# Deeper down-projection lag in the MoE phase and an earlier decay, transpose and convolution schedule in the Mamba phase

A Trainium2 kernel in raw Bass, reviewed for correctness before it was run.

## The reference

~~~python
import numpy as np
import jax
import jax.numpy as jnp
def _softmax(x, axis=-1):
    return jax.nn.softmax(x, axis=axis)
def _gelu(x):
    return jax.nn.gelu(x, approximate=True)
def _silu(x):
    return jax.nn.silu(x)
def _sigmoid(x):
    return jax.nn.sigmoid(x)
def _layernorm(x, axis=-1, eps=1e-05):
    m = jnp.mean(x, axis=axis, keepdims=True)
    v = jnp.var(x, axis=axis, keepdims=True)
    return (x - m) / jnp.sqrt(v + eps)
def _scatter_add(tgt, idx, src, axis=0):
    return tgt.at[idx].add(src)
def _segment_sum(src, seg, n):
    return jax.ops.segment_sum(src, seg, n)
kernel_name = 'mk_macaron_d1_jaxref_r8_f62fdc'
def setup_inputs(seed: int=0):
    np.random.seed(seed)
    _w = jnp.asarray
    def _L0_attn_setup():
        import jax, jax.numpy as jnp
        import numpy as np
        import math
        D_MODEL = 128
        D_STATE = 16
        D_CONV = 4
        EXPAND = 2
        D_INNER = EXPAND * D_MODEL
        D_HALF = D_INNER // 2
        DT_RANK = math.ceil(D_MODEL / 16)
        BATCH = 4
        SEQLEN = 128
        def _dwconv_same(x, K, b):
            k = K.shape[-1]
            y = jax.lax.conv_general_dilated(x, K, window_strides=(1,), padding=[((k - 1) // 2, k // 2)], dimension_numbers=('NCH', 'OIH', 'NCH'), feature_group_count=x.shape[1])
            return y + b[None, :, None]
        def _selective_scan(u, delta, A, Bm, Cm, Dp):
            dA = jnp.exp(jnp.einsum('bdl,dn->lbdn', delta, A))
            dBu = jnp.einsum('bdl,bnl,bdl->lbdn', delta, Bm, u)
            Ct = jnp.transpose(Cm, (2, 0, 1))
            h0 = jnp.zeros(dA.shape[1:], dA.dtype)
            def step(h, inp):
                dA_t, dBu_t, C_t = inp
                h = dA_t * h + dBu_t
                return (h, jnp.einsum('bdn,bn->bd', h, C_t))
            _, ys = jax.lax.scan(step, h0, (dA, dBu, Ct))
            y = jnp.transpose(ys, (1, 2, 0))
            return y + u * Dp[None, :, None]
        key = jax.random.key(seed)
        ks = jax.random.split(key, 10)
        def s(k, shape, scale):
            return jax.random.normal(k, shape, jnp.float32) * scale
        hidden_states = jax.random.normal(ks[0], (BATCH, SEQLEN, D_MODEL), jnp.float32)
        W_in = s(ks[1], (D_MODEL, D_INNER), D_MODEL ** (-0.5))
        W_xproj = s(ks[2], (D_HALF, DT_RANK + 2 * D_STATE), D_HALF ** (-0.5))
        dt_init_std = DT_RANK ** (-0.5)
        W_dt = jax.random.uniform(ks[3], (DT_RANK, D_HALF), jnp.float32, -dt_init_std, dt_init_std)
        dt = jnp.exp(jax.random.uniform(ks[4], (D_HALF,), jnp.float32, math.log(0.001), math.log(0.1)))
        dt = jnp.clip(dt, 0.0001, None)
        b_dt = dt + jnp.log(-jnp.expm1(-dt))
        A_log = jnp.log(jnp.tile(jnp.arange(1, D_STATE + 1, dtype=jnp.float32)[None, :], (D_HALF, 1)))
        D = jnp.ones((D_HALF,), jnp.float32)
        W_out = s(ks[5], (D_INNER, D_MODEL), D_INNER ** (-0.5))
        K_x = s(ks[6], (D_HALF, 1, D_CONV), 0.3)
        b_x = jnp.zeros((D_HALF,), jnp.float32)
        K_z = s(ks[7], (D_HALF, 1, D_CONV), 0.3)
        b_z = jnp.zeros((D_HALF,), jnp.float32)
        return dict(hidden_states=hidden_states, W_in=W_in, W_xproj=W_xproj, W_dt=W_dt, b_dt=b_dt, A_log=A_log, D=D, W_out=W_out, K_x=K_x, b_x=b_x, K_z=K_z, b_z=b_z)
    _L0_attn_in = _L0_attn_setup()
    def _L0_ffn_setup():
        import jax, jax.numpy as jnp
        import numpy as np
        B, S, D = (1, 256, 128)
        E, F = (16, 128)
        NG, TKG, K = (4, 2, 4)
        NSH = 2
        SCALE = 2.5
        STD = 0.02
        EPG = E // NG
        def _route(x_flat, router_w, bias):
            logits = x_flat.astype(jnp.float32) @ router_w.T
            scores = jax.nn.sigmoid(logits)
            s = scores + bias[None, :]
            sg = s.reshape(-1, NG, EPG)
            group_score = jax.lax.top_k(sg, 2)[0].sum(-1)
            gidx = jax.lax.top_k(group_score, TKG)[1]
            gmask = jnp.sum(jax.nn.one_hot(gidx, NG, dtype=jnp.float32), axis=1) > 0
            emask = jnp.repeat(gmask, EPG, axis=1)
            masked = jnp.where(emask, s, -1.0)
            topk_idx = jax.lax.top_k(masked, K)[1]
            tw = jnp.take_along_axis(scores, topk_idx, axis=1)
            tw = tw / (tw.sum(-1, keepdims=True) + 1e-20)
            tw = tw * SCALE
            return (topk_idx, tw)
        key = jax.random.key(seed)
        ks = jax.random.split(key, 8)
        return {'hidden_states': jax.random.normal(ks[0], (B, S, D), jnp.float32), 'router_w': jax.random.normal(ks[1], (E, D), jnp.float32) * STD, 'bias': jnp.zeros((E,), jnp.float32), 'gate_w': jax.random.normal(ks[2], (E, D, F), jnp.float32) * STD, 'up_w': jax.random.normal(ks[3], (E, D, F), jnp.float32) * STD, 'down_w': jax.random.normal(ks[4], (E, F, D), jnp.float32) * STD, 'sh_gate_w': jax.random.normal(ks[5], (D, NSH * F), jnp.float32) * STD, 'sh_up_w': jax.random.normal(ks[6], (D, NSH * F), jnp.float32) * STD, 'sh_down_w': jax.random.normal(ks[7], (NSH * F, D), jnp.float32) * STD}
    _L0_ffn_in = _L0_ffn_setup()
    _d = {'L0_attn_hidden_states': _L0_attn_in['hidden_states'], 'L0_attn_W_in': _L0_attn_in['W_in'], 'L0_attn_W_xproj': _L0_attn_in['W_xproj'], 'L0_attn_W_dt': _L0_attn_in['W_dt'], 'L0_attn_b_dt': _L0_attn_in['b_dt'], 'L0_attn_A_log': _L0_attn_in['A_log'], 'L0_attn_D': _L0_attn_in['D'], 'L0_attn_W_out': _L0_attn_in['W_out'], 'L0_attn_K_x': _L0_attn_in['K_x'], 'L0_attn_b_x': _L0_attn_in['b_x'], 'L0_attn_K_z': _L0_attn_in['K_z'], 'L0_attn_b_z': _L0_attn_in['b_z'], 'L0_ffn_router_w': _L0_ffn_in['router_w'], 'L0_ffn_bias': _L0_ffn_in['bias'], 'L0_ffn_gate_w': _L0_ffn_in['gate_w'], 'L0_ffn_up_w': _L0_ffn_in['up_w'], 'L0_ffn_down_w': _L0_ffn_in['down_w'], 'L0_ffn_sh_gate_w': _L0_ffn_in['sh_gate_w'], 'L0_ffn_sh_up_w': _L0_ffn_in['sh_up_w'], 'L0_ffn_sh_down_w': _L0_ffn_in['sh_down_w']}
    _x0 = _d['L0_attn_hidden_states']
    _d['L0_attn_hidden_states'] = jax.random.normal(jax.random.fold_in(jax.random.key(seed), 1), (8, 512, 128), dtype=_x0.dtype)
    del _x0
    return _d
def reference(L0_attn_hidden_states, L0_attn_W_in, L0_attn_W_xproj, L0_attn_W_dt, L0_attn_b_dt, L0_attn_A_log, L0_attn_D, L0_attn_W_out, L0_attn_K_x, L0_attn_b_x, L0_attn_K_z, L0_attn_b_z, L0_ffn_router_w, L0_ffn_bias, L0_ffn_gate_w, L0_ffn_up_w, L0_ffn_down_w, L0_ffn_sh_gate_w, L0_ffn_sh_up_w, L0_ffn_sh_down_w):
    def _L0_attn_ref(hidden_states, W_in, W_xproj, W_dt, b_dt, A_log, D, W_out, K_x, b_x, K_z, b_z):
        import jax, jax.numpy as jnp
        import numpy as np
        import math
        D_MODEL = 128
        D_STATE = 16
        D_CONV = 4
        EXPAND = 2
        D_INNER = EXPAND * D_MODEL
        D_HALF = D_INNER // 2
        DT_RANK = math.ceil(D_MODEL / 16)
        BATCH = 4
        SEQLEN = 128
        def _dwconv_same(x, K, b):
            k = K.shape[-1]
            y = jax.lax.conv_general_dilated(x, K, window_strides=(1,), padding=[((k - 1) // 2, k // 2)], dimension_numbers=('NCH', 'OIH', 'NCH'), feature_group_count=x.shape[1])
            return y + b[None, :, None]
        def _selective_scan(u, delta, A, Bm, Cm, Dp):
            dA = jnp.exp(jnp.einsum('bdl,dn->lbdn', delta, A))
            dBu = jnp.einsum('bdl,bnl,bdl->lbdn', delta, Bm, u)
            Ct = jnp.transpose(Cm, (2, 0, 1))
            h0 = jnp.zeros(dA.shape[1:], dA.dtype)
            def step(h, inp):
                dA_t, dBu_t, C_t = inp
                h = dA_t * h + dBu_t
                return (h, jnp.einsum('bdn,bn->bd', h, C_t))
            _, ys = jax.lax.scan(step, h0, (dA, dBu, Ct))
            y = jnp.transpose(ys, (1, 2, 0))
            return y + u * Dp[None, :, None]
        xz = jnp.transpose(hidden_states @ W_in, (0, 2, 1))
        x, z = jnp.split(xz, 2, axis=1)
        A = -jnp.exp(A_log)
        x = jax.nn.gelu(_dwconv_same(x, K_x, b_x), approximate=False)
        z = jax.nn.gelu(_dwconv_same(z, K_z, b_z), approximate=False)
        x_dbl = jnp.einsum('bdl,de->ble', x, W_xproj)
        dt, Bm, Cm = jnp.split(x_dbl, [DT_RANK, DT_RANK + D_STATE], axis=-1)
        dt = jnp.transpose(dt @ W_dt, (0, 2, 1))
        Bm = jnp.transpose(Bm, (0, 2, 1))
        Cm = jnp.transpose(Cm, (0, 2, 1))
        delta = jax.nn.softplus(dt + b_dt[None, :, None])
        y = _selective_scan(x, delta, A, Bm, Cm, D)
        y = jnp.transpose(jnp.concatenate([y, z], axis=1), (0, 2, 1))
        return y @ W_out
    def _L0_ffn_ref(hidden_states, router_w, bias, gate_w, up_w, down_w, sh_gate_w, sh_up_w, sh_down_w):
        import jax, jax.numpy as jnp
        import numpy as np
        B, S, D = (1, 256, 128)
        E, F = (16, 128)
        NG, TKG, K = (4, 2, 4)
        NSH = 2
        SCALE = 2.5
        STD = 0.02
        EPG = E // NG
        def _route(x_flat, router_w, bias):
            logits = x_flat.astype(jnp.float32) @ router_w.T
            scores = jax.nn.sigmoid(logits)
            s = scores + bias[None, :]
            sg = s.reshape(-1, NG, EPG)
            group_score = jax.lax.top_k(sg, 2)[0].sum(-1)
            gidx = jax.lax.top_k(group_score, TKG)[1]
            gmask = jnp.sum(jax.nn.one_hot(gidx, NG, dtype=jnp.float32), axis=1) > 0
            emask = jnp.repeat(gmask, EPG, axis=1)
            masked = jnp.where(emask, s, -1.0)
            topk_idx = jax.lax.top_k(masked, K)[1]
            tw = jnp.take_along_axis(scores, topk_idx, axis=1)
            tw = tw / (tw.sum(-1, keepdims=True) + 1e-20)
            tw = tw * SCALE
            return (topk_idx, tw)
        x = hidden_states.reshape(-1, D)
        topk_idx, tw = _route(x, router_w, bias)
        combine = (jax.nn.one_hot(topk_idx, E, dtype=tw.dtype) * tw[..., None]).sum(1)
        h = jnp.einsum('td,edf->etf', x, gate_w)
        u = jnp.einsum('td,edf->etf', x, up_w)
        y = jnp.einsum('etf,efd->etd', jax.nn.silu(h) * u, down_w)
        routed = jnp.einsum('etd,te->td', y, combine)
        sh = jax.nn.silu(x @ sh_gate_w) * (x @ sh_up_w) @ sh_down_w
        return (routed + sh).reshape(hidden_states.shape)
    x = L0_attn_hidden_states
    x = x + 0.5 * _L0_ffn_ref(_layernorm(x, axis=-1), L0_ffn_router_w, L0_ffn_bias, L0_ffn_gate_w, L0_ffn_up_w, L0_ffn_down_w, L0_ffn_sh_gate_w, L0_ffn_sh_up_w, L0_ffn_sh_down_w)
    x = x + _L0_attn_ref(_layernorm(x, axis=-1), L0_attn_W_in, L0_attn_W_xproj, L0_attn_W_dt, L0_attn_b_dt, L0_attn_A_log, L0_attn_D, L0_attn_W_out, L0_attn_K_x, L0_attn_b_x, L0_attn_K_z, L0_attn_b_z)
    x = x + 0.5 * _L0_ffn_ref(_layernorm(x, axis=-1), L0_ffn_router_w, L0_ffn_bias, L0_ffn_gate_w, L0_ffn_up_w, L0_ffn_down_w, L0_ffn_sh_gate_w, L0_ffn_sh_up_w, L0_ffn_sh_down_w)
    return x
_drawn_inputs = setup_inputs
def setup_inputs(seed=0):
    import zlib
    import numpy as np
    out = dict(_drawn_inputs(seed))
    spreads = {'L0_attn_D': (1.0, 0.2),
     'L0_attn_b_x': (0.0, 0.1),
     'L0_attn_b_z': (0.0, 0.1),
     'L0_ffn_bias': (0.0, 0.8)}
    factors = {'L0_attn_W_xproj': 4.737,
     'L0_attn_W_dt': 8.0,
     'L0_attn_b_dt': 8.0,
     'L0_attn_A_log': 8.0,
     'L0_ffn_router_w': 8.0,
     'L0_ffn_gate_w': 8.0,
     'L0_ffn_up_w': 8.0,
     'L0_ffn_down_w': 8.0,
     'L0_ffn_sh_gate_w': 7.472,
     'L0_ffn_sh_up_w': 7.369,
     'L0_ffn_sh_down_w': 7.382}
    for name, (base, spread) in spreads.items():
        noise = np.random.default_rng([zlib.crc32(name.encode()), seed]).standard_normal(out[name].shape)
        drawn = base * np.exp(spread * noise) if base else spread * noise
        out[name] = jnp.asarray(drawn.astype(out[name].dtype))
    for name, factor in factors.items():
        out[name] = (out[name] * factor).astype(out[name].dtype)
    return out
~~~

## The kernel before

This version passed the check below.

Parts that the change does not touch are left out, as marked.

~~~python
import numpy as np
import concourse.bass as bass
from concourse import mybir
from contextlib import ExitStack
FP32 = mybir.dt.float32
F32R = mybir.dt.float32r
BF16 = mybir.dt.bfloat16
ALU = mybir.AluOpType
ACT = mybir.ActivationFunctionType
AX = mybir.AxisListType
P = 128
D = 128
BATCH, SEQ = 8, 512
TT = SEQ // P
E, NSH = 16, 2
NE = E + NSH
GROUPS, TOP_EXPERTS, TOP_GROUPS = 4, 4, 2
EPG = E // GROUPS
ROUTE_SCALE = 2.5
NS, RANK, TAPS = 16, 8, 4
EPS = 1e-5
LAG = 2
PARTS = 3
PAIRS = NS // 2
ARTANH = (2.000000007920744, 0.6666631469061967, 0.4002490989378386, 0.2796060834260729, 0.2817830977129628)
LN_STEPS = 2 * TT + 1
class Steps:
    def __init__(self, eng, sem, base):
        self.eng, self.sem, self.base, self.n = eng, sem, base, 0
    def do(self, ins):
        ins.then_inc(self.sem, 1)
# ... lines 32 to 34 left out
    def settle_apart(self):
        self.settle()
        self.eng.sem_inc(self.sem, 1)
        self.n += 1
def program(nc, x_in, w_in, w_xproj, w_dt, b_dt, a_log, d_skip, w_out, k_x, b_x, k_z, b_z,
            router_w, route_bias, gate_w, up_w, down_w, sh_gate_w, sh_up_w, sh_down_w, out):
    ctx = ExitStack()
    with ctx:
        def sb(name, shape, dt=FP32):
            return ctx.enter_context(nc.sbuf_tensor(name, shape, dt))
        def sem(name):
            return ctx.enter_context(nc.semaphore(name))
        x_sb = sb("x_sb", [P, BATCH + 2, TT, D])
        ident = sb("ident", [P, P])
        ident_bf = sb("ident_bf", [P, P], BF16)
        w_hi = sb("w_hi", [P, NE, 3, P], F32R)
        w_lo = sb("w_lo", [P, NE, 3, P], F32R)
        stage = sb("stage", [P, NE, 3, P])
        xn = sb("xn", [P, TT, D])
        stats = sb("stats", [P, TT, 6])
# ... lines 55 to 58 left out
        bank = [ctx.enter_context(nc.psum_tensor(f"bank{n}", [P, 2, SEQ], FP32)) for n in range(4)]
# ... lines 60 to 63 left out
        same_tile = sb("same_tile", [P, TT, E])
        xt = sb("xt", [P, SEQ])
        x_hi = sb("x_hi", [P, SEQ], F32R)
        x_lo = sb("x_lo", [P, SEQ], F32R)
        sg = sb("sg", [P, 2, SEQ])
        act = sb("act", [P, 2, SEQ])
        act_hi = sb("act_hi", [P, 3, SEQ], F32R)
        act_lo = sb("act_lo", [P, 3, SEQ], F32R)
        out_t = sb("out_t", [P, SEQ])
        c_t = sb("c_t", [P, SEQ], BF16)
        c_parts = sb("c_parts", [P, TT, P], BF16)
        th = sb("th", [P, TT, E])
        score = sb("score", [P, TT, E])
# ... lines 77 to 120 left out
        SMALL_LOADS = TT + 11
        def load_expert(eng, q):
            if q < NSH:
                cols = slice(q * P, (q + 1) * P)
                srcs = (sh_gate_w[:, cols], sh_up_w[:, cols], sh_down_w[cols, :])
            else:
                srcs = (gate_w[q - NSH], up_w[q - NSH], down_w[q - NSH])
            for n, src in enumerate(srcs):
                eng.dma_start(stage[:, q, n, :], src).then_inc(ld_w[q], 16)
        with nc.Block() as block:
            @block.sync
            def _(sp):
                sp.dma_start(x_sb[:, 1], x_in[0].rearrange("(t p) d -> p t d", p=P)).then_inc(ld_x, 16)
                sp.dma_start(router_sb[:, :], router_w).then_inc(ld_m, 16)
                for q in range(0, NE, 2):
                    load_expert(sp, q)
                for b in range(1, BATCH):
                    sp.dma_start(x_sb[:, b + 1], x_in[b].rearrange("(t p) d -> p t d", p=P)).then_inc(ld_xr, 16)
                sp.wait_ge(ld_xr, 16 * (BATCH - 1))
            @block.scalar
            def _(act_e):
                for q in range(1, NE, 2):
                    load_expert(act_e, q)
                for q in range(NE):
                    act_e.wait_ge(ld_w[q], 48)
                    nc.scalar.activation(w_hi[:, q], stage[:, q], ACT.Copy).then_inc(c_hi, 1)
# ... lines 147 to 182 left out
                                                     fill=1.0, base=-part * E, pattern=[[-1, E], [0, P]],
                                                     channel_multiplier=1))
                    steps.do(nc.gpsimd.affine_select(out=sel_n[:], in_=sel_n[:], compare_op=ALU.not_equal,
                                                     fill=1.0, base=-part * 2 * NS,
                                                     pattern=[[-1, 2 * NS], [0, P]], channel_multiplier=1))
                    steps.settle()
            @block.vector
            def _(dve):
                zero = Steps(dve, c_zero, 0)
                for m in (x_sb[:, 0], x_sb[:, BATCH + 1], c_parts[:], act_hi[:, 1:3].bitcast(FP32),
                          act_lo[:, 1:3].bitcast(FP32), x_pad[:, 0:1], x_pad[:, SEQ + 1:SEQ + TAPS - 1],
                          bc_parts[0][:], bc_parts[1][:], u[1][:], z[1][:], y_sb[:]):
                    zero.do(nc.vector.memset(m, 0.0))
                zero.do(nc.vector.memset(same_tile[:], 1.0))
                zero.settle()
                zero.do(nc.vector.memset(same_tile[:, :, 0:1], 0.0))
                for q in range(NE):
                    dve.wait_ge(c_hi, q + 1)
                    nc.vector.tensor_tensor(w_lo[:, q], stage[:, q], w_hi[:, q].bitcast(FP32),
                                            ALU.subtract).then_inc(c_lo, 1)
                dve.wait_ge(ld_b, 16 * SMALL_LOADS)
                for h in range(2):
                    for k in range(TAPS):
                        nc.vector.tensor_tensor(w_tap[:, h, k, :], w_in_sb[:, h, :], taps_row[:, h, :, k],
                                                ALU.mult).then_inc(m_dve, 1)
# ... lines 208 to 220 left out
        moe_phase(nc, ctx, "f2", moe, out)
def norm_stats(nc, steps, x_sb, slot, stats, mean_var, var_eps, ready):
    for t in range(TT):
        steps.do(nc.vector.bn_stats(stats[:, t, :], x_sb[:, slot, t, :]))
    steps.settle_apart()
    for t in range(TT):
        steps.do(nc.vector.bn_aggr(mean_var[:, t, :], stats[:, t, :]))
    steps.settle()
    nc.vector.tensor_scalar(var_eps[:, :], mean_var[:, :, 1], EPS, None, ALU.add).then_inc(ready, 1)
def norm_apply(nc, x_sb, slot, xn, mean_var, rstd, done):
    for t in range(TT):
        nc.vector.tensor_scalar(xn[:, t, :], x_sb[:, slot, t, :], mean_var[:, t, 0:1], rstd[:, t:t + 1],
                                ALU.subtract, ALU.mult).then_inc(done, 1)
def moe_phase(nc, ctx, tag, m, out):
    (x_sb, ident, ident_bf, w_hi, w_lo, xn, stats, mean_var, var_eps, rstd, minus_half, bank, router_sb,
     bias_sb, sel_e, before, same_tile, xt, x_hi, x_lo, sg, act, act_hi, act_lo, out_t, c_t, c_parts, th,
     score, biased, pair_sum, g_score, g_ge, g_gt, g_rank, g_in, masked, top8, above, tied, n_above, tie_at,
     picked, total, comb, rest) = (m[n] for n in (
         "x_sb ident ident_bf w_hi w_lo xn stats mean_var var_eps rstd minus_half bank router_sb bias_sb "
         "sel_e before same_tile xt x_hi x_lo sg act act_hi act_lo out_t c_t c_parts th score biased "
         "pair_sum g_score g_ge g_gt g_rank g_in masked top8 above tied n_above tie_at picked total comb "
         "rest").split())
# ... lines 243 to 245 left out
    def sem(name):
        return ctx.enter_context(nc.semaphore(f"{tag}_{name}"))
# ... lines 248 to 251 left out
    hi_ready = sem("hi_ready")
    lo_ready = sem("lo_ready")
    down_done = sem("down_done")
    acc_read, ot_ready, x_added = sem("acc_read"), sem("ot_ready"), sem("x_added")
    var_ready, rstd_ready, xn_ready = sem("var_ready"), sem("rstd_ready"), sem("xn_ready")
    xt_ready, xt_copied, logits_ready, tanh_ready = (
        sem("xt_ready"), sem("xt_copied"), sem("logits_ready"), sem("tanh_ready"))
    parts_ready, ct_ready, ct_copied, x_split = (
        sem("parts_ready"), sem("ct_ready"), sem("ct_copied"), sem("x_split"))
    norm_step, route_step, stored = sem("norm_step"), sem("route_step"), sem("stored")
    ROUTE_STEPS = 34
    with nc.Block() as block:
        @block.sync
        def _(sp):
            if out is not None:
                rows = out.rearrange("b (t p) d -> b p t d", p=P)
                with sp.Fori(0, BATCH) as i:
                    sp.wait_ge(x_added, i + 2)
                    sp.dma_start(rows[i], x_sb[:, i + 1]).then_inc(stored, 16)
                sp.wait_ge(stored, 16 * BATCH)
        @block.gpsimd
        def _(pool):
# ... lines 274 to 276 left out
            norm_root(0)
            with pool.Fori(0, BATCH) as i:
                for k in range(NE):
                    if k == 4:
                        norm_root(i + 1)
                    g = i * NE + k
                    pool.wait_ge(hi_ready, g + 1)
                    nc.gpsimd.tensor_tensor(act_lo[:, k % 3], act[:, k % 2], act_hi[:, k % 3].bitcast(FP32),
                                            ALU.subtract).then_inc(lo_ready, 1)
        @block.scalar
        def _(ae):
            nc.scalar.preload_act_table_set("silu_and_others")
            def copy_xt(r):
                ae.wait_ge(xt_ready, r + 1)
                nc.scalar.activation(xt[:, :], misc, ACT.Copy).then_inc(xt_copied, 1)
            def tanh(r):
                ae.wait_ge(logits_ready, r + 1)
                nc.scalar.activation(th[:].rearrange("p t e -> p (t e)"), misc[:, 0:TT * E], ACT.Tanh,
                                     scale=0.5).then_inc(tanh_ready, 1)
# ... lines 296 to 299 left out
            with ae.Fori(0, BATCH) as i:
                for k in range(NE):
                    g = i * NE + k
                    if k == 0:
                        ae.wait_ge(ct_ready, i + 1)
                        nc.scalar.activation(c_t[:, :], misc_bf[:, 0:SEQ], ACT.Copy).then_inc(ct_copied, 1)
                    ae.wait_ge(h_ready, g + 1)
                    ae.wait_ge(act_ready, g + 1)
                    nc.scalar.activation(sg[:, k % 2], h_bank[:, k % 2], ACT.Silu).then_inc(sg_ready, 1)
                    for j in ([k - 1] if k else []) + ([k] if k == NE - 1 else []):
                        ae.wait_ge(act_ready, i * NE + j + 3)
                        ae.wait_ge(down_done, i * NE + j + 1)
                        nc.scalar.activation(act_hi[:, j % 3], act[:, j % 2], ACT.Copy).then_inc(hi_ready, 1)
                    if k == 2:
                        ae.wait_ge(down_done, i * NE + 3)
                        read_acc(i)
                    if k == 7:
                        ae.wait_ge(x_split, 2 * i + 2)
                        copy_xt(i + 1)
                    if k == 8:
                        tanh(i + 1)
            ae.wait_ge(down_done, BATCH * NE + 3)
            ae.wait_ge(ot_ready, BATCH)
            read_acc(BATCH)
        @block.vector
        def _(dve):
            dve.sem_inc(sg_ready, 2)
            dve.sem_inc(w_done, 2)
            dve.sem_inc(act_ready, 2)
            dve.sem_inc(lo_ready, 2)
            dve.sem_inc(down_done, 1)
            def stats_of(r, slot):
                steps = Steps(dve, norm_step, r * LN_STEPS)
                norm_stats(nc, steps, x_sb, slot, stats, mean_var, var_eps, var_ready)
            def apply_to(r, slot):
                dve.wait_ge(rstd_ready, r + 1)
                norm_apply(nc, x_sb, slot, xn, mean_var, rstd, xn_ready)
            def route(r, first=False):
                s = Steps(dve, route_step, r * ROUTE_STEPS)
# ... lines 339 to 412 left out
                if not first:
                    dve.wait_ge(ct_ready, r)
                s.do(nc.vector.tensor_copy(c_parts[:, :, 0:E], comb[:]))
                s.settle()
                s.do(nc.vector.tensor_tensor(rest[:], comb[:], c_parts[:, :, 0:E], ALU.subtract))
                s.settle()
                s.do(nc.vector.tensor_copy(c_parts[:, :, E:2 * E], rest[:]))
                s.settle()
                nc.vector.tensor_tensor(c_parts[:, :, 2 * E:3 * E], rest[:], c_parts[:, :, E:2 * E],
                                        ALU.subtract).then_inc(parts_ready, 1)
                assert s.n == ROUTE_STEPS, s.n
                yield
            def split_x(r):
                dve.wait_ge(xt_copied, r + 1)
                nc.vector.tensor_copy(x_hi[:, :], xt[:, :]).then_inc(x_split, 1)
                dve.wait_ge(x_split, 2 * r + 1)
                nc.vector.tensor_tensor(x_lo[:, :], xt[:, :], x_hi[:, :].bitcast(FP32),
                                        ALU.subtract).then_inc(x_split, 1)
            def add_rows(i):
                dve.wait_ge(ot_ready, i + 1)
                nc.vector.tensor_tensor(x_sb[:, i], x_sb[:, i], misc.rearrange("p (t d) -> p t d", t=TT),
                                        ALU.add).then_inc(x_added, 1)
            stats_of(0, 1)
            apply_to(0, 1)
# ... lines 437 to 439 left out
            with dve.Fori(0, BATCH) as i:
                routing = route(i + 1)
                for k in range(NE):
                    g = i * NE + k
                    dve.wait_ge(sg_ready, g + 3)
                    if k >= NSH:
                        r = i * E + (k - NSH)
                        dve.wait_ge(cb_ready, r + 1)
                        nc.vector.tensor_tensor(sg[:, k % 2], sg[:, k % 2], c_bank[:, k % 2],
                                                ALU.mult).then_inc(w_done, 1)
                    dve.wait_ge(u_ready, g + 1)
                    if k == NE - 1:
                        split_x(i + 1)
                    if k >= NSH:
                        dve.wait_ge(w_done, r + 3)
                    dve.wait_ge(lo_ready, g + 1)
                    nc.vector.tensor_tensor(act[:, k % 2], sg[:, k % 2], u_bank[:, k % 2],
                                            ALU.mult).then_inc(act_ready, 1)
                    if k == 3:
                        stats_of(i + 1, i + 2)
                    if k == 4:
                        add_rows(i)
                    if k == 5:
                        dve.wait_ge(xt_ready, i + 1)
                        apply_to(i + 1, i + 2)
                    if 9 <= k <= 14:
                        next(routing)
            add_rows(BATCH)
            dve.wait_ge(x_added, BATCH + 1)
        @block.tensor
        def _(pe):
            def transpose_xn(r):
# ... lines 472 to 475 left out
            def logits(r):
                pe.wait_ge(xt_copied, r + 1)
                for t in range(TT):
                    last = nc.tensor.matmul(misc[:, t * E:(t + 1) * E], xt[:, t * P:(t + 1) * P],
                                            router_sb[:, :], start=True, stop=True)
                last.then_inc(logits_ready, 1)
            def transpose_parts(r):
                pe.wait_ge(tanh_ready, r + 1)
                pe.wait_ge(parts_ready, r + 1)
                for t in range(TT):
                    last = nc.tensor.transpose(misc_bf[:, t * P:(t + 1) * P], c_parts[:, t, :], ident_bf[:, :])
                last.then_inc(ct_ready, 1)
            def down(i, k):
                j = k % NE
                pe.wait_ge(lo_ready, i * NE + k + 3)
                if k == 0:
                    pe.wait_ge(acc_read, i + 1)
                dt = w_hi[:, j, 2, :], w_lo[:, j, 2, :]
                first, last = j == 0, j == NE - 1
                nc.tensor.matmul(acc, dt[0], act_hi[:, j % 3], start=first, stop=False, skip_group_check=True)
                nc.tensor.matmul(acc, dt[1], act_hi[:, j % 3], start=False, stop=False, skip_group_check=True)
                nc.tensor.matmul(acc, dt[0], act_lo[:, j % 3], start=False, stop=last,
                                 skip_group_check=True).then_inc(down_done, 1)
            def transpose_out(i):
                pe.wait_ge(acc_read, i + 1)
# ... lines 501 to 508 left out
            logits(0)
            nc.tensor.matmul(acc, w_hi[:, 0, 2, :], act_hi[:, 1], start=True, stop=True)
            transpose_parts(0)
            with pe.Fori(0, BATCH) as i:
                for k in range(NE):
                    g = i * NE + k
                    if k < LAG:
                        down(i, k - LAG)
                    if k == 0:
                        pe.wait_ge(x_split, 2 * i + 2)
# ... lines 519 to 521 left out
                    product(u_bank[:, k % 2], 1, k).then_inc(u_ready, 1)
                    if k >= NSH:
                        r = i * E + (k - NSH)
                        pe.wait_ge(ct_copied, i + 1)
                        pe.wait_ge(w_done, r + 1)
                        nc.tensor.matmul(c_bank[:, k % 2], sel_e[:, k - NSH, :], c_t[:, :], start=True,
                                         stop=True).then_inc(cb_ready, 1)
                    if k >= LAG:
                        down(i, k - LAG)
                    if k == 3:
                        pe.wait_ge(ct_copied, i + 1)
                        transpose_out(i)
                    if k == 6:
                        pe.wait_ge(x_added, i + 1)
                        transpose_xn(i + 1)
                    if k == 8:
                        logits(i + 1)
                    if k == NE - 1:
                        transpose_parts(i + 1)
            pe.wait_ge(ct_ready, BATCH + 1)
            for k in range(-LAG, 0):
                down(BATCH, k)
            transpose_out(BATCH)
def mamba_phase(nc, ctx, m):
    (x_sb, ident, xn, stats, mean_var, var_eps, rstd, minus_half, bank, w_tap, w_xp, w_delta, w_out_sb,
     b_x_sb, b_z_sb, b_dt_sb, d_sb, a_neg, sel_n, x_pad, u, z, delta, du, bc_parts, y_sb, stage) = (
        m[n] for n in (
            "x_sb ident xn stats mean_var var_eps rstd minus_half bank w_tap w_xp w_delta w_out_sb b_x_sb "
            "b_z_sb b_dt_sb d_sb a_neg sel_n x_pad u z delta du bc_parts y_sb stage").split())
    b_bank, c_bank = bank[0], bank[1]
    y_acc, misc = bank[2][:, 0, :], bank[2][:, 1, :]
# ... lines 553 to 555 left out
    def place(*shape):
        n = int(np.prod(shape))
        at[0] += n
        v = room[:, at[0] - n:at[0]]
        return v.rearrange("p (a s l) -> p a s l", a=shape[0], s=shape[1]) if len(shape) == 3 else (
            v.rearrange("p (s l) -> p s l", s=shape[0]) if len(shape) == 2 else v)
    decay = place(2, 2, SEQ)
    state_in = place(2, SEQ)
    state = place(2, SEQ)
    state_c = place(2, 2, SEQ)
    soft_abs, soft_relu, soft_e, soft_t = m["sg"][:, 0], m["sg"][:, 1], m["act"][:, 0], m["act"][:, 1]
    soft_q, rest, second = m["out_t"][:, :], m["xt"][:, :], m["c_t"][:, :]
    assert at[0] <= NE * 3 * P
    def sem(name):
        return ctx.enter_context(nc.semaphore(f"mb_{name}"))
    var_ready, rstd_ready, xn_ready, norm_step = (
        sem("var_ready"), sem("rstd_ready"), sem("xn_ready"), sem("norm_step"))
    xt_ready, xt_copied, conv_ready, gated = sem("xt_ready"), sem("xt_copied"), sem("conv_ready"), sem("gated")
    bc_ready, dt_ready = sem("bc_ready"), sem("dt_ready")
    first_part, rest_ready, second_part, parts_ready = (
        sem("first_part"), sem("rest_ready"), sem("second_part"), sem("parts_ready"))
    soft_act, soft_dve, du_ready = sem("soft_act"), sem("soft_dve"), sem("du_ready")
    b_ready, c_ready, decay_ready = sem("b_ready"), sem("c_ready"), sem("decay_ready")
    in_done = sem("in_done")
    scan_done = sem("scan_done")
    mul_done = sem("mul_done")
    sum_done = sem("sum_done")
    out_ready = sem("out_ready")
    y_ready, x_added, zeroed = sem("y_ready"), sem("x_added"), sem("zeroed")
    ACT_SOFT, DVE_SOFT = 3, 10
    with nc.Block() as block:
        @block.gpsimd
        def _(pool):
            with pool.Fori(0, BATCH + 1) as r:
                pool.wait_ge(var_ready, r + 1)
                nc.gpsimd.tensor_tensor(rstd[:, :], var_eps[:, :], minus_half[:, :], ALU.pow).then_inc(rstd_ready, 1)
        @block.scalar
        def _(ae):
            def copy_xt(r):
                ae.wait_ge(xt_ready, r + 1)
                nc.scalar.activation(x_pad[:, 1:SEQ + 1], misc, ACT.Copy).then_inc(xt_copied, 1)
            def gelus(r, q):
                ae.wait_ge(conv_ready, 2 * r + 1)
                nc.scalar.activation(u[q][:, :], front[:, 0, :], ACT.Gelu, bias=b_x_sb[:, 0:1]).then_inc(gated, 1)
                ae.wait_ge(conv_ready, 2 * r + 2)
                nc.scalar.activation(z[q][:, :], front[:, 1, :], ACT.Gelu, bias=b_z_sb[:, 0:1]).then_inc(gated, 1)
                nc.scalar.preload_act_table_set("exp_and_others")
            def parts(r, q):
                ae.wait_ge(bc_ready, r + 1)
                nc.scalar.activation(bc_parts[q][0:2 * NS, :], front[0:2 * NS, 0, :], ACT.Copy).then_inc(first_part, 1)
                ae.wait_ge(rest_ready, r + 1)
                nc.scalar.activation(second[0:2 * NS, :], rest[0:2 * NS, :], ACT.Copy).then_inc(second_part, 1)
                nc.scalar.activation(bc_parts[q][2 * NS:4 * NS, :], rest[0:2 * NS, :], ACT.Copy).then_inc(parts_ready, 1)
            def soft(r):
                base = r * ACT_SOFT
                ae.wait_ge(dt_ready, r + 1)
                nc.scalar.activation(soft_abs, front[:, 1, :], ACT.Abs, bias=b_dt_sb[:, 0:1]).then_inc(soft_act, 1)
                nc.scalar.activation(soft_relu, front[:, 1, :], ACT.Relu, bias=b_dt_sb[:, 0:1]).then_inc(soft_act, 1)
                ae.wait_ge(soft_act, base + 2)
                nc.scalar.activation(soft_e, soft_abs, ACT.Exp, scale=-1.0).then_inc(soft_act, 1)
            def decays(i, n, q):
                ae.wait_ge(scan_done, i * PAIRS + n + 1)
                if n == 0:
                    ae.wait_ge(soft_dve, (i + 1) * DVE_SOFT)
                for s in range(2):
                    nc.scalar.activation(decay[:, n % 2, s, 1:SEQ], delta[q][:, 1:SEQ], ACT.Exp,
                                         scale=a_neg[:, 2 * n + s:2 * n + s + 1]).then_inc(decay_ready, 1)
            copy_xt(0)
            gelus(0, 0)
            parts(0, 0)
            soft(0)
            ae.wait_ge(zeroed, 3)
            with ae.Fori(0, BATCH // 2) as turn:
                for q in range(2):
                    i = turn * 2 + q
                    for n in range(PAIRS):
                        decays(i, n, q)
                        if n == 3:
                            ae.wait_ge(conv_ready, 2 * i + 2)
                            copy_xt(i + 1)
                        if n == 4:
                            ae.wait_ge(y_ready, i + 1)
                            ae.wait_ge(out_ready, i + 2)
                            gelus(i + 1, 1 - q)
                        if n == 5:
                            parts(i + 1, 1 - q)
                            ae.wait_ge(soft_dve, (i + 1) * DVE_SOFT)
                            soft(i + 1)
        @block.vector
        def _(dve):
            def stats_of(r, slot):
                steps = Steps(dve, norm_step, r * LN_STEPS)
                norm_stats(nc, steps, x_sb, slot, stats, mean_var, var_eps, var_ready)
            def apply_to(r, slot):
                dve.wait_ge(rstd_ready, r + 1)
                norm_apply(nc, x_sb, slot, xn, mean_var, rstd, xn_ready)
            def parts(r, q):
                dve.wait_ge(first_part, r + 1)
# ... lines 654 to 658 left out
            def soft(r, q):
# ... lines 660 to 668 left out
                step(nc.vector.tensor_scalar(soft_q, soft_t, ARTANH[4], ARTANH[3], ALU.mult, ALU.add))
                step(nc.vector.tensor_tensor(soft_q, soft_q, soft_t, ALU.mult))
                for c in (2, 1):
                    step(nc.vector.scalar_tensor_tensor(soft_q, soft_q, ARTANH[c], soft_t, ALU.add, ALU.mult))
                step(nc.vector.scalar_tensor_tensor(soft_q, soft_q, ARTANH[0], soft_e, ALU.add, ALU.mult))
                step(nc.vector.tensor_tensor(delta[q][:, :], soft_q, soft_relu, ALU.add))
                assert count.n == DVE_SOFT
                nc.vector.tensor_tensor(du[q][:, :], delta[q][:, :], u[q][:, :], ALU.mult).then_inc(du_ready, 1)
            dve.sem_inc(scan_done, 2)
            for credited in (mul_done, sum_done, out_ready):
                dve.sem_inc(credited, 1)
            for v in (decay[:, 0, :, 0:1], decay[:, 1, :, 0:1], y_acc):
                nc.vector.memset(v, 0.0).then_inc(zeroed, 1)
            stats_of(0, 1)
            apply_to(0, 1)
            parts(0, 0)
            soft(0, 0)
            with dve.Fori(0, BATCH // 2) as turn:
                for q in range(2):
                    i = turn * 2 + q
                    for n in range(PAIRS):
                        g = i * PAIRS + n
                        dve.wait_ge(b_ready, g + 1)
                        if n == 0:
                            dve.wait_ge(du_ready, i + 1)
                        dve.wait_ge(scan_done, g + 2)
                        nc.vector.tensor_tensor(state_in, du[q][:, :].unsqueeze(1).broadcast_to([P, 2, SEQ]),
                                                b_bank[:], ALU.mult).then_inc(in_done, 1)
                        dve.wait_ge(decay_ready, 2 * g + 2)
                        dve.wait_ge(in_done, g + 1)
                        dve.wait_ge(mul_done, g + 1)
                        nc.vector.tensor_tensor_scan(
                            state.rearrange("p s l -> p (s l)"), decay[:, n % 2].rearrange("p s l -> p (s l)"),
# ... lines 702 to 704 left out
                        if n >= 2:
                            dve.wait_ge(sum_done, g)
                        nc.vector.tensor_tensor(state_c[:, n % 2], state, c_bank[:], ALU.mult).then_inc(mul_done, 1)
                        if n == 0:
                            dve.wait_ge(sum_done, i * PAIRS + 1)
                            dve.wait_ge(out_ready, i + 1)
                            nc.vector.scalar_tensor_tensor(y_sb[:, :], u[1 - q][:, :], d_sb[:, 0:1], y_acc,
                                                           ALU.mult, ALU.add).then_inc(y_ready, 1)
                            stats_of(i + 1, i + 2)
                        if n == 1:
                            dve.wait_ge(xt_ready, i + 1)
                            apply_to(i + 1, i + 2)
                        if n == 2:
                            dve.wait_ge(out_ready, i + 2)
                            nc.vector.tensor_tensor(x_sb[:, i], x_sb[:, i],
                                                    misc.rearrange("p (t d) -> p t d", t=TT),
                                                    ALU.add).then_inc(x_added, 1)
                        if n == 5:
                            parts(i + 1, 1 - q)
                        if n == 6:
                            soft(i + 1, 1 - q)
            dve.wait_ge(sum_done, BATCH * PAIRS + 1)
            dve.wait_ge(out_ready, BATCH + 1)
            nc.vector.scalar_tensor_tensor(y_sb[:, :], u[1][:, :], d_sb[:, 0:1], y_acc, ALU.mult,
                                           ALU.add).then_inc(y_ready, 1)
            dve.wait_ge(out_ready, BATCH + 2)
            nc.vector.tensor_tensor(x_sb[:, BATCH], x_sb[:, BATCH], misc.rearrange("p (t d) -> p t d", t=TT),
                                    ALU.add).then_inc(x_added, 1)
            dve.wait_ge(x_added, BATCH + 1)
        @block.tensor
        def _(pe):
            def transpose_xn(r):
                pe.wait_ge(xn_ready, TT * (r + 1))
                for t in range(TT):
                    last = nc.tensor.transpose(misc[:, t * P:(t + 1) * P], xn[:, t, :], ident[:, :])
                last.then_inc(xt_ready, 1)
            def conv(r):
                pe.wait_ge(xt_copied, r + 1)
                for h in range(2):
                    for k in range(TAPS):
                        last = nc.tensor.matmul(front[:, h, :], w_tap[:, h, k, :], x_pad[:, k:k + SEQ],
                                                start=(k == 0), stop=(k == TAPS - 1))
                    last.then_inc(conv_ready, 1)
            def project(r, q):
# ... lines 749 to 758 left out
            def add_states(i, n):
                pe.wait_ge(mul_done, i * PAIRS + n + 2)
                if n == 0:
                    pe.wait_ge(y_ready, i + 1)
                for s in range(2):
                    last = nc.tensor.matmul(y_acc, ident[:, :], state_c[:, n % 2, s, :],
                                            start=(n == 0 and s == 0), stop=(n == PAIRS - 1 and s == 1))
                last.then_inc(sum_done, 1)
            def project_out(i, q):
                pe.wait_ge(y_ready, i + 1)
                for t in range(TT):
                    cols = slice(t * P, (t + 1) * P)
                    nc.tensor.matmul(misc[:, cols], y_sb[:, cols], w_out_sb[:, 0, :], start=True, stop=False)
                    last = nc.tensor.matmul(misc[:, cols], z[1 - q][:, cols], w_out_sb[:, 1, :], start=False,
                                            stop=True)
                last.then_inc(out_ready, 1)
            transpose_xn(0)
            conv(0)
            project(0, 0)
            pe.wait_ge(parts_ready, 2)
            spread(b_bank, 0, 0, 0, 0).then_inc(b_ready, 1)
            pe.wait_ge(zeroed, 3)
            with pe.Fori(0, BATCH // 2) as turn:
                for q in range(2):
                    i = turn * 2 + q
                    for n in range(PAIRS):
                        g = i * PAIRS + n
                        pe.wait_ge(mul_done, g + 1)
                        spread(c_bank, i, n, q, 1).then_inc(c_ready, 1)
                        if n:
                            add_states(i, n - 1)
                        pe.wait_ge(in_done, g + 1)
                        if n < PAIRS - 1:
                            spread(b_bank, i, n + 1, q, 0).then_inc(b_ready, 1)
                        else:
                            pe.wait_ge(parts_ready, 2 * (i + 2))
                            spread(b_bank, i, 0, 1 - q, 0).then_inc(b_ready, 1)
                            add_states(i, n)
                        if n == 1:
                            project_out(i, q)
                        if n == 3:
                            pe.wait_ge(x_added, i + 1)
                            transpose_xn(i + 1)
                        if n == 4:
                            conv(i + 1)
                        if n == 5:
                            project(i + 1, 1 - q)
            project_out(BATCH, 0)
_INS = ["L0_attn_hidden_states", "L0_attn_W_in", "L0_attn_W_xproj", "L0_attn_W_dt", "L0_attn_b_dt",
        "L0_attn_A_log", "L0_attn_D", "L0_attn_W_out", "L0_attn_K_x", "L0_attn_b_x", "L0_attn_K_z",
        "L0_attn_b_z", "L0_ffn_router_w", "L0_ffn_bias", "L0_ffn_gate_w", "L0_ffn_up_w", "L0_ffn_down_w",
        "L0_ffn_sh_gate_w", "L0_ffn_sh_up_w", "L0_ffn_sh_down_w"]
_COLUMNS = {"L0_attn_b_dt", "L0_attn_D", "L0_attn_b_x", "L0_attn_b_z"}
def kernel(**inputs):
    import concourse.bacc as _bacc
# ... lines 814 to 816 left out
    for name in _INS:
# ... lines 818 to 820 left out
        elif name in ("L0_attn_K_x", "L0_attn_K_z"):
            a = a.reshape(P * TAPS)
        elif name == "L0_ffn_router_w":
            a = a.T
        a = np.ascontiguousarray(a)
        arrays[f"in_{name}"] = a
        args.append(nc.dram_tensor(f"in_{name}", a.shape, mybir.dt.from_np(a.dtype), kind="ExternalInput").ap())
    args.append(nc.dram_tensor("out_0", (BATCH, SEQ, D), FP32, kind="ExternalOutput").ap())
# ... lines 829 to 832 left out
~~~

## The change

The MoE phase lets the down product trail its expert by three steps instead of two, so the tensor engine waits less for the high/low split of the activations. The `lo_ready` credit, the `lo_ready` and `down_done` waits and the accumulator read-out shift with `LAG`. The Mamba phase computes each decay pair one step ahead. It also moves the next batch's transpose, convolution and projection earlier, ahead of or beside the output projection that shares `misc`, with `x_added` now credited by one to guard that bank.

~~~diff
--- before.py
+++ after.py
@@ -18,9 +18,9 @@
 EPG = E // GROUPS
 ROUTE_SCALE = 2.5
 NS, RANK, TAPS = 16, 8, 4
 EPS = 1e-5
-LAG = 2
+LAG = 3
 PARTS = 3
 PAIRS = NS // 2
 ARTANH = (2.000000007920744, 0.6666631469061967, 0.4002490989378386, 0.2796060834260729, 0.2817830977129628)
 LN_STEPS = 2 * TT + 1
@@ -188,10 +188,10 @@
                     steps.settle()
             @block.vector
             def _(dve):
                 zero = Steps(dve, c_zero, 0)
-                for m in (x_sb[:, 0], x_sb[:, BATCH + 1], c_parts[:], act_hi[:, 1:3].bitcast(FP32),
-                          act_lo[:, 1:3].bitcast(FP32), x_pad[:, 0:1], x_pad[:, SEQ + 1:SEQ + TAPS - 1],
+                for m in (x_sb[:, 0], x_sb[:, BATCH + 1], c_parts[:], act_hi[:].bitcast(FP32),
+                          act_lo[:].bitcast(FP32), x_pad[:, 0:1], x_pad[:, SEQ + 1:SEQ + TAPS - 1],
                           bc_parts[0][:], bc_parts[1][:], u[1][:], z[1][:], y_sb[:]):
                     zero.do(nc.vector.memset(m, 0.0))
                 zero.do(nc.vector.memset(same_tile[:], 1.0))
                 zero.settle()
@@ -307,27 +307,27 @@
                     ae.wait_ge(act_ready, g + 1)
                     nc.scalar.activation(sg[:, k % 2], h_bank[:, k % 2], ACT.Silu).then_inc(sg_ready, 1)
                     for j in ([k - 1] if k else []) + ([k] if k == NE - 1 else []):
                         ae.wait_ge(act_ready, i * NE + j + 3)
-                        ae.wait_ge(down_done, i * NE + j + 1)
+                        ae.wait_ge(down_done, i * NE + j + LAG - 1)
                         nc.scalar.activation(act_hi[:, j % 3], act[:, j % 2], ACT.Copy).then_inc(hi_ready, 1)
-                    if k == 2:
-                        ae.wait_ge(down_done, i * NE + 3)
+                    if k == LAG:
+                        ae.wait_ge(down_done, i * NE + LAG + 1)
                         read_acc(i)
                     if k == 7:
                         ae.wait_ge(x_split, 2 * i + 2)
                         copy_xt(i + 1)
                     if k == 8:
                         tanh(i + 1)
-            ae.wait_ge(down_done, BATCH * NE + 3)
+            ae.wait_ge(down_done, BATCH * NE + LAG + 1)
             ae.wait_ge(ot_ready, BATCH)
             read_acc(BATCH)
         @block.vector
         def _(dve):
             dve.sem_inc(sg_ready, 2)
             dve.sem_inc(w_done, 2)
             dve.sem_inc(act_ready, 2)
-            dve.sem_inc(lo_ready, 2)
+            dve.sem_inc(lo_ready, LAG)
             dve.sem_inc(down_done, 1)
             def stats_of(r, slot):
                 steps = Steps(dve, norm_step, r * LN_STEPS)
                 norm_stats(nc, steps, x_sb, slot, stats, mean_var, var_eps, var_ready)
@@ -451,16 +451,16 @@
                     if k == NE - 1:
                         split_x(i + 1)
                     if k >= NSH:
                         dve.wait_ge(w_done, r + 3)
-                    dve.wait_ge(lo_ready, g + 1)
+                    dve.wait_ge(lo_ready, g + LAG - 1)
                     nc.vector.tensor_tensor(act[:, k % 2], sg[:, k % 2], u_bank[:, k % 2],
                                             ALU.mult).then_inc(act_ready, 1)
                     if k == 3:
                         stats_of(i + 1, i + 2)
+                    if k == 5:
+                        add_rows(i)
                     if k == 4:
-                        add_rows(i)
-                    if k == 5:
                         dve.wait_ge(xt_ready, i + 1)
                         apply_to(i + 1, i + 2)
                     if 9 <= k <= 14:
                         next(routing)
@@ -486,9 +486,9 @@
                     last = nc.tensor.transpose(misc_bf[:, t * P:(t + 1) * P], c_parts[:, t, :], ident_bf[:, :])
                 last.then_inc(ct_ready, 1)
             def down(i, k):
                 j = k % NE
-                pe.wait_ge(lo_ready, i * NE + k + 3)
+                pe.wait_ge(lo_ready, i * NE + k + 1 + LAG)
                 if k == 0:
                     pe.wait_ge(acc_read, i + 1)
                 dt = w_hi[:, j, 2, :], w_lo[:, j, 2, :]
                 first, last = j == 0, j == NE - 1
@@ -527,9 +527,9 @@
                         nc.tensor.matmul(c_bank[:, k % 2], sel_e[:, k - NSH, :], c_t[:, :], start=True,
                                          stop=True).then_inc(cb_ready, 1)
                     if k >= LAG:
                         down(i, k - LAG)
-                    if k == 3:
+                    if k == 4:
                         pe.wait_ge(ct_copied, i + 1)
                         transpose_out(i)
                     if k == 6:
                         pe.wait_ge(x_added, i + 1)
@@ -580,9 +580,10 @@
     scan_done = sem("scan_done")
     mul_done = sem("mul_done")
     sum_done = sem("sum_done")
     out_ready = sem("out_ready")
-    y_ready, x_added, zeroed = sem("y_ready"), sem("x_added"), sem("zeroed")
+    x_added = sem("x_added")
+    y_ready, zeroed = sem("y_ready"), sem("zeroed")
     ACT_SOFT, DVE_SOFT = 3, 10
     with nc.Block() as block:
         @block.gpsimd
         def _(pool):
@@ -624,21 +625,25 @@
             gelus(0, 0)
             parts(0, 0)
             soft(0)
             ae.wait_ge(zeroed, 3)
+            decays(0, 0, 0)
             with ae.Fori(0, BATCH // 2) as turn:
                 for q in range(2):
                     i = turn * 2 + q
                     for n in range(PAIRS):
-                        decays(i, n, q)
-                        if n == 3:
+                        if n < PAIRS - 1:
+                            decays(i, n + 1, q)
+                        else:
+                            decays(i + 1, 0, 1 - q)
+                        if n == 2:
                             ae.wait_ge(conv_ready, 2 * i + 2)
                             copy_xt(i + 1)
-                        if n == 4:
+                        if n == 3:
                             ae.wait_ge(y_ready, i + 1)
                             ae.wait_ge(out_ready, i + 2)
                             gelus(i + 1, 1 - q)
-                        if n == 5:
+                        if n == 4:
                             parts(i + 1, 1 - q)
                             ae.wait_ge(soft_dve, (i + 1) * DVE_SOFT)
                             soft(i + 1)
         @block.vector
@@ -674,9 +679,9 @@
                 step(nc.vector.tensor_tensor(delta[q][:, :], soft_q, soft_relu, ALU.add))
                 assert count.n == DVE_SOFT
                 nc.vector.tensor_tensor(du[q][:, :], delta[q][:, :], u[q][:, :], ALU.mult).then_inc(du_ready, 1)
             dve.sem_inc(scan_done, 2)
-            for credited in (mul_done, sum_done, out_ready):
+            for credited in (mul_done, sum_done, out_ready, x_added):
                 dve.sem_inc(credited, 1)
             for v in (decay[:, 0, :, 0:1], decay[:, 1, :, 0:1], y_acc):
                 nc.vector.memset(v, 0.0).then_inc(zeroed, 1)
             stats_of(0, 1)
@@ -713,9 +718,9 @@
                             stats_of(i + 1, i + 2)
                         if n == 1:
                             dve.wait_ge(xt_ready, i + 1)
                             apply_to(i + 1, i + 2)
-                        if n == 2:
+                        if n == 4:
                             dve.wait_ge(out_ready, i + 2)
                             nc.vector.tensor_tensor(x_sb[:, i], x_sb[:, i],
                                                     misc.rearrange("p (t d) -> p t d", t=TT),
                                                     ALU.add).then_inc(x_added, 1)
@@ -729,12 +734,13 @@
                                            ALU.add).then_inc(y_ready, 1)
             dve.wait_ge(out_ready, BATCH + 2)
             nc.vector.tensor_tensor(x_sb[:, BATCH], x_sb[:, BATCH], misc.rearrange("p (t d) -> p t d", t=TT),
                                     ALU.add).then_inc(x_added, 1)
-            dve.wait_ge(x_added, BATCH + 1)
+            dve.wait_ge(x_added, BATCH + 2)
         @block.tensor
         def _(pe):
             def transpose_xn(r):
+                pe.wait_ge(x_added, r)
                 pe.wait_ge(xn_ready, TT * (r + 1))
                 for t in range(TT):
                     last = nc.tensor.transpose(misc[:, t * P:(t + 1) * P], xn[:, t, :], ident[:, :])
                 last.then_inc(xt_ready, 1)
@@ -771,8 +777,9 @@
                     nc.tensor.matmul(misc[:, cols], y_sb[:, cols], w_out_sb[:, 0, :], start=True, stop=False)
                     last = nc.tensor.matmul(misc[:, cols], z[1 - q][:, cols], w_out_sb[:, 1, :], start=False,
                                             stop=True)
                 last.then_inc(out_ready, 1)
+            pe.wait_ge(zeroed, 1)
             transpose_xn(0)
             conv(0)
             project(0, 0)
             pe.wait_ge(parts_ready, 2)
@@ -794,15 +801,14 @@
                             pe.wait_ge(parts_ready, 2 * (i + 2))
                             spread(b_bank, i, 0, 1 - q, 0).then_inc(b_ready, 1)
                             add_states(i, n)
                         if n == 1:
+                            transpose_xn(i + 1)
+                        if n == 2:
+                            pe.wait_ge(xt_copied, i + 2)
                             project_out(i, q)
-                        if n == 3:
-                            pe.wait_ge(x_added, i + 1)
-                            transpose_xn(i + 1)
+                            conv(i + 1)
                         if n == 4:
-                            conv(i + 1)
-                        if n == 5:
                             project(i + 1, 1 - q)
             project_out(BATCH, 0)
 _INS = ["L0_attn_hidden_states", "L0_attn_W_in", "L0_attn_W_xproj", "L0_attn_W_dt", "L0_attn_b_dt",
         "L0_attn_A_log", "L0_attn_D", "L0_attn_W_out", "L0_attn_K_x", "L0_attn_b_x", "L0_attn_K_z",
~~~

## The check

The check is the build for the chip, then a run in the instruction-level simulator with its race detector on. The run must end, and the outputs must be finite and agree with the reference within bounds. The ways it can end:

A. it passes
B. a data race: two accesses to the same memory (SBUF, PSUM or DRAM) that nothing orders, a PSUM bank conflict among them
C. a semaphore race: a wait that different increments can meet, or an increment or clear that is not ordered with a wait and can change what the wait sees
D. deadlock or hang: instructions wait on each other for ever, whether the build finds the cycle, the simulator stops, or the run times out
E. NaN or inf turns up in an output or on the way
F. wrong values: finite, but they differ from the reference by more than the check allows
G. a read of memory that was never written or still holds another tile's data, or an access out of bounds
H. the build refuses the kernel: no space, an operand or instruction that the hardware rules do not allow, or a check of the builder such as low-precision accumulation
I. the chip stops the program with an error

## The review, before the run

**MoE counts.** `down_done` starts with credit 1, and the downs now begin at g = -3. The down of global expert g therefore leaves it at g + 5.
- `act_hi` slot g % 3 may be rewritten after down g-3, which leaves g + 2. The wait `i * NE + j + LAG - 1` is exactly that.
- NE = 18 is a multiple of 3, so slots line up across batches.
- `act_lo` follows through `hi_ready`.
- `lo_ready` has credit 3. `down` waits for g + 4, which is lo(g). The vector wait g + 2 gives lo(g-2), the last reader of `act[:, k % 2]`.

**Credits against engine increments.** The first PE down comes after `transpose_parts(0)`, which waits for `parts_ready` from DVE. DVE issues that after all its `sem_inc` credits. Pool's first `lo_ready` depends on `act_ready` from DVE in the same way.

**Accumulator.** down(i,-1) leaves `down_done` at 18i + 4, which equals `i * NE + LAG + 1`. `read_acc` at k = 3 needs only products of step 3 and act(2). PE issues those products before down(i,0) blocks on `acc_read`, so there is no cycle. At the tail, the wait `BATCH * NE + LAG + 1` matches down(BATCH,-1).

**Uninitialised reads.** The extra dummy down uses j = 15, slot 0. The memsets now cover all of `act_hi` and `act_lo`. In f2 the leftovers are finite and land in `x_sb[:, 0]`, which is never stored.

**MoE `misc` and `xn`.** `transpose_out` at k = 4 follows `ct_copied`. `add_rows` at k = 5 waits for `ot_ready`, and `transpose_xn` at k = 6 waits for `x_added`. The earlier `apply_to` at k = 4 needs Pool's root after lo(3). That needs silu(4) and down(i,0), neither of which waits for DVE beyond act(4). It stalls but does not lock.

**Mamba decays.** `decays(g)` still waits until scan g-2 is done, because `scan_done` has credit 2. The pre-loop call plus seven calls of n + 1 and one for (i+1, 0) preserve order and the count 2g + 2. The call for the next batch waits `soft_dve` (i+2)·10, produced by DVE at n = 6. The spare pair for batch 8 waits for 63 scans, writes slot 0 only, and has no later reader.

**Mamba deadlock trace.**
- PE n = 1 waits for `xn_ready` from DVE n = 1. Of PE's own n = 1 work, DVE needs only c(1) for that, already spread.
- PE n = 2 waits `xt_copied` i+2. ACT reaches that copy after scan(i,1).
- ACT n = 3 gelus need `out_ready` i+2 and conv(i+1), both from PE n = 2.
- ACT n = 4 parts need `rest_ready` from DVE n = 5. DVE has decay 5, since it was issued before parts. b(5) precedes `project` on PE, and PE reaches c(5) after `project`.

**Mamba `misc`.** The order is transpose(i+1), ACT copy, project_out(i), DVE add at n = 4, next transpose.
- `xt_copied` i+2 guards the second write.
- `pe.wait_ge(x_added, r)` with credit 1 gives add(i-1) before transpose(i+1).
- The last value is 1 + 8 + 1 = 10 = BATCH + 2.
- `zeroed` ≥ 1 puts the credit before the first wait on it.
- `y_acc` is the other half of `bank[2]`, a separate 2 KiB bank. Per the Trainium skill's "PSUM — Partial Sum Buffer", a zero region stays within one bank, so transposes cannot disturb its open accumulation group.

**`front`.** conv(i+1) at n = 2 follows `xt_copied` i+2. ACT signals that after its soft(i) and parts(i) reads, and after `rest_ready` covers the DVE read.

**`z`, `u`, `x_pad`.** `out_ready` i+2, `y_ready` i+1 and `conv_ready` 2i+2 still cover these.

**Least trust.** The closing `project_out(BATCH, 0)` overwrites `misc`, which DVE's add in iteration 7 read. No PE wait names `x_added` = 9, since the last transpose asks only for 8. The order comes from `y_ready` BATCH+1, raised by a later DVE instruction. The Trainium skill's "TensorE: Matmul & The Clock Gate" calls ACT and DVE strict FIFO. The passing version already relies on ordered ACT completions for `decay_ready`, where two pairs can be in flight. So this should be accepted.

**Numerics.** Arithmetic and accumulation order are unchanged. Shapes and dtypes are unchanged except for the wider memsets.

A 0.73, B 0.12, C 0.04, D 0.04, E 0.01, F 0.03, G 0.01, H 0.01, I 0.01

Forecast: A

## The result

The version passed the check.

## Which parts matter

Each of these was run through the same check:

- the change without its part at lines 321 to 455 (from `ae.wait_ge(down_done, BATCH * NE + 3)`) of the kernel before: deadlocked ("DeadlockException: Deadlock detected! / simulate(): machine quiescent with 20 timeline(s) still parked — deadlock: /   core 0 I-1054: parked on SemWait { wait: SyncWait { sync_type: semaphore, id: 139, ant_name: Some("f1_ot_ready"), wait_mode: sem_ge_imm, wait_value: Some(9), wait_reg: None }, receive_overhead_ns: 7 }")
- the change without its part at lines 584 to 636 (from `y_ready, x_added, zeroed = sem("y_ready"), sem("x_added"), sem("zeroed`) of the kernel before: deadlocked ("DeadlockException: Deadlock detected! / simulate(): machine quiescent with 24 timeline(s) still parked — deadlock: /   core 0 I-1498: parked on SemWait { wait: SyncWait { sync_type: semaphore, id: 155, ant_name: Some("mb_var_ready"), wait_mode: sem_ge_reg, wait_value: None, wait_reg: Some("Pool_tmp_1495") }, receive_overhead_ns: 35 }")
- the change without its part at lines 733 to 804 (from `dve.wait_ge(x_added, BATCH + 1)`) of the kernel before: gave wrong values ("output 0 (8, 512, 128): relative error 4.817e-01 (under 2e-2 is asked for); farthest at (2, 455, 107): -4.303840637207031 for 83.17118835449219")

## Why

The build and the simulator run passed, so the counts below are consistent with the simulator. Three runs with a part left out show what carries the change.

**`lo_ready` and the lag.** The down product of global expert g waits for `i * NE + k + 1 + LAG`, which is g + 4. With the credit `dve.sem_inc(lo_ready, LAG)`, the low part of expert g brings the count to exactly g + 4. The first left-out run restored the credit of 2, the DVE wait `g + 1` and the final wait `BATCH * NE + 3`, while `LAG` stayed 3. By count, each down then waits for the low part of the next expert. That only costs time until the tail. There `down(BATCH, -1)` needs 147, while 144 increments and a credit of 2 give 146.

In code order on PE, `transpose_out(BATCH)` stands after that down. On DVE, `add_rows(BATCH)` stands after the loop and waits `ot_ready` 9, so DVE waits for PE, and PE waits for a count that cannot come. The tool line names `f1_ot_ready` with wait value 9, which fits. That `transpose_out` raises `ot_ready` is inferred from the calls and the wait value.

**`act_hi` slots.** Three slots now hold a lag of three. `down_done` starts at 1 and three dummy downs come first, so down g leaves g + 5. The write of slot j % 3 waits `i * NE + j + LAG - 1`, which is down j - 3, the last reader of that slot. A wait one lower would no longer name that read (not run). For most experts `h_ready` already follows that down in PE order, but for the last expert of a batch no other wait shown does.

**Decays one step ahead.** ACT at n = 4 now runs `parts(i + 1, 1 - q)`, which waits `rest_ready`. DVE's matching `parts` stands at n = 5, after the scan of n = 5. In the full change ACT issues `decays(i, n + 1, q)` before that `parts`, so DVE has decay 5.

The second left-out run restored `decays(i, n, q)` and the old places of the copy and the gelus, but kept `parts` at n = 4. On ACT, decay 5 then stands after `parts`. On DVE, `parts` stands after the scan that waits for decay 5. Each waits for the other in the first batch. The run deadlocked. Its one printed line, `mb_var_ready`, shows Pool waiting for later statistics, a bystander; the cycle itself is read from the code.

**`misc` and `x_added`.** The new order is transpose(i+1), ACT copy, `project_out(i)`, DVE add at n = 4. `pe.wait_ge(xt_copied, i + 2)` guards the second write. `pe.wait_ge(x_added, r)`, with r = i + 1 and a credit of 1, means the add of iteration i - 1, the last reader before the transpose.

The third left-out run restored the PE order but kept the credit and the DVE add at n = 4. The old `pe.wait_ge(x_added, i + 1)` is the same number, but the credit supplies one of it. PE at n = 3 then transposes over the projection before DVE at n = 4 reads it. The run gave a relative error of 4.817e-01. It ended without a deadlock.

**What is not settled.** No run isolates the wider memsets, the `read_acc` wait, or the move of `add_rows`, `apply_to` and `transpose_out` in the MoE loop. The closing `project_out(BATCH, 0)` has no wait naming the last in-loop add. It is ordered through counts that later DVE instructions raise, the last of them `y_ready` BATCH + 1. The passing run accepts that, but no variant tests it.

## On a chip

A pass leaves open whether the real timing keeps the closing overwrite of `misc` behind DVE's last in-loop add, since that order rests on DVE finishing its instructions in order. The Trainium skill's "TensorE: Matmul & The Clock Gate" calls DVE's queue strict FIFO; no wait shown names the add itself before the overwrite, though later DVE instructions stand between the two.

## The review in hindsight

The forecast was right. Two steps mattered most, and the left-out runs fit both. The first is "DVE has decay 5, since it was issued before parts": without the early decays the same `parts` placement deadlocked. The second is "`pe.wait_ge(x_added, r)` with credit 1 gives add(i-1) before transpose(i+1)", paired with "`xt_copied` i+2 guards the second write": with the credit kept and the PE order restored, the values came out wrong.

The count "`down` waits for g + 4, which is lo(g)" is the one whose credit the first left-out run broke. The place named as deserving least trust, the closing `project_out(BATCH, 0)`, held in the simulator; its reasoning was sound and no run contradicts it.

## What to carry to other kernels

When a semaphore gains a credit, reread every wait on it: the same number now names an earlier event, and a wait left in its old place can let a buffer be overwritten without any hang. When a lag grows, work out the last trip, because a credit one too small may cost only time until the tail can no longer reach its count. When a stage moves earlier on one engine, list what the partner engine needs before its matching stage, and issue that first. In a deadlock report the printed waiter may be a bystander.
